# A change to a kernel

A Trainium2 kernel in raw Bass. Each change is traced through the code before it is run; then its result is given, and at the end why.

## The inputs

From the reference program:

~~~python
kernel_name = 'mk_adj_resnorm_d2_adj_512_050c91'
_drawn_inputs = setup_inputs
def setup_inputs(seed: int = 0):
    np.random.seed(seed)
    _w = jnp.asarray
    def _rec_inputs():
        import jax
        import jax.numpy as jnp
        _gk = jax.random.key(seed)
        x = -0.0002928 + 1 * jax.random.normal(jax.random.fold_in(_gk, 1), (3327, 512), jnp.float32)
        _a = jax.random.bernoulli(jax.random.fold_in(_gk, 2), 0.00961827, (3327, 3327))
        _af = _a.astype(jnp.float32)
        adj = _af
        return x, adj
    x, adj = _rec_inputs()
    def _L0_gnn_setup():
        import jax, jax.numpy as jnp
        import numpy as np
        N = 8192
        D = 512
        L = 2
        NEG_SLOPE = 0.01
        def _gat_layer(x, W, adj):
            proj = x @ W
            Wh, Ws = jnp.split(proj, 2, axis=-1)
            scores = Wh @ Ws.T
            a = jax.nn.softmax(scores, axis=-1) * adj
            out = a @ Wh
            out = out + x
            return jax.nn.leaky_relu(out, NEG_SLOPE)
        key = jax.random.key(seed)
        k1, k2, k3 = jax.random.split(key, 3)
        inputs = jax.random.normal(k1, (N, D), dtype=jnp.float32)
        adj = jax.random.randint(k2, (N, N), 0, 2).astype(jnp.float32)
        W_stack = jax.random.normal(k3, (L, D, 2 * D), dtype=jnp.float32) * (1.0 / np.sqrt(D))
        return {'inputs': inputs, 'adj': adj, 'W_stack': W_stack}
    _L0_gnn_all = _L0_gnn_setup()
    _L0_gnn_in = {k: v for k, v in _L0_gnn_all.items() if k in ('W_stack', )}
    del _L0_gnn_all
    def _L1_gnn_setup():
        import jax, jax.numpy as jnp
        import numpy as np
        def _bin_sign(v):
            return jnp.sign(v)
        def _bin_sign_z(v):
            return jnp.maximum(jnp.sign(v), 0.0)
        key = jax.random.key(seed)
        k1, k2, k3 = jax.random.split(key, 3)
        N, D_IN, D_OUT = (8192, 512, 512)
        x = jax.random.normal(k1, (N, D_IN), dtype=jnp.float32)
        support = jax.random.uniform(k2, (N, N), dtype=jnp.float32)
        weight = jax.random.normal(k3, (D_OUT, D_IN), dtype=jnp.float32)
        return {'x': x, 'support': support, 'weight': weight}
    _L1_gnn_all = _L1_gnn_setup()
    _L1_gnn_in = {k: v for k, v in _L1_gnn_all.items() if k in ('weight', )}
    del _L1_gnn_all
    return {
        "x": x,
        "adj": adj,
        "L0_gnn_W_stack": _L0_gnn_in["W_stack"],
        "L1_gnn_weight": _L1_gnn_in["weight"],
    }
def setup_inputs(seed=0):
    import zlib
    import numpy as np
    out = dict(_drawn_inputs(seed))
    spreads = {}
    factors = {}
    for name, (base, spread) in spreads.items():
        noise = np.random.default_rng([zlib.crc32(name.encode()), seed]).standard_normal(out[name].shape)
        drawn = base * np.exp(spread * noise) if base else spread * noise
        out[name] = jnp.asarray(drawn.astype(out[name].dtype))
    for name, factor in factors.items():
        out[name] = (out[name] * factor).astype(out[name].dtype)
    return out
~~~

## The kernel

This version passes the check below. Parts that the changes do not touch are left out, as marked.

~~~python
import math
from contextlib import ExitStack
import concourse.bass as bass
from concourse import mybir
from concourse.alu_op_type import AluOpType as ALU
ACT = mybir.ActivationFunctionType
F32 = mybir.dt.float32
F32R = mybir.dt.float32r
F16 = mybir.dt.float16
BF16 = mybir.dt.bfloat16
U16 = mybir.dt.uint16
U32 = mybir.dt.uint32
AX_X = mybir.AxisListType.X
REDUCE_MAX = bass.bass_isa.ReduceOp.max
P = 128
HI, LO = 0, 1
BANK = 512
# ... lines 18 to 64 left out
def build(nc, N, x, adj, adj_t, w_stack, weight, out):
    NP, D = x.shape
    T = NP // P
    DC = D // P
    J = T // 2
    LAYERS = w_stack.shape[0]
    assert T == 4 * WIDE + 2 and D == BANK
    with ExitStack() as whole:
        def sem(name):
            return whole.enter_context(nc.semaphore(name))
        def keep(name, shape, dt):
            return whole.enter_context(nc.sbuf_tensor(name, shape, dt))
        kept = {
# ... lines 78 to 80 left out
            "evict": keep("evict", [P, T], F32),
            "var_eps": keep("var_eps", [P, T], F32),
# ... lines 83 to 89 stand in the diff
            "exp_done", "masked", "probs_hi", "probs_split", "mixed", "accumulated", "x_used", "rows_done",
            "adj_checked", "pad_zeroed", "weight_loaded", "negative_made", "signs_made", "signs_turned",
            "above", "bits_turned", "sign_products", "products_kept")}
        sems.update({name: [sem(f"{name}{r}") for r in range(count)] for name, count in (
# ... lines 94 to 96 left out
        sems["q_ready"] = [[sem(f"q_ready{b}{n}") for n in range(3)] for b in (0, 1)]
        sems["probs_ready"] = [[sem(f"probs_ready{b}{u}") for u in (0, 1)] for b in range(LAG)]
        dram = {
            "out": out, "x_first": x, "adj": adj, "adj_t": adj_t, "w_stack": w_stack, "weight": weight,
            "x_mid": nc.dram_tensor("x_mid", [NP, D], F32, kind="Internal").ap(),
# ... lines 102 to 107 stand in the diff
            values_at = ceil_div(nc.sbuf_base, 32) * 32
            held = {
                "values": s.enter_context(nc.sbuf_tensor("values", [P, T, 2, D], F16)),
                "keys_t": s.enter_context(nc.sbuf_tensor("keys_t", [P, 2, 7, 2, 2 * WIDE * P], F16)),
                "keys_last": s.enter_context(nc.sbuf_tensor("keys_last", [P, 2, DC, 2 * P], F16)),
                "banks": s.enter_context(nc.psum_tensor("banks", [P, 8, BANK], F32)),
            }
            def small(name, shape, dt):
                return s.enter_context(nc.sbuf_tensor(name, shape, dt))
            def at(offset, name, shape, dt):
                return nc.alloc_sbuf_tensor_at(name, shape, dt, offset=ARENA + offset)
            projects = [project(nc, sems, layer, dram, kept, held, small, at, T, DC, D) for layer in range(LAYERS)]
            held["products_r"] = nc.alloc_sbuf_tensor_at("products_r", [P, T, D], F32R, offset=values_at)
            signs = {}
            binary = binary_layer(nc, sem, sems, LAYERS, dram, kept, held, small, at, signs, T, DC, D)
# ... lines 123 to 156 left out
SCALE, KEY_SCALE_INV2, NEG_INV2, OUT_SCALE, W_SCALE = 0, 1, 2, 3, 4
B12, B11, B21, B22, T1, T2, T3, T4 = range(8)
A11, A12, A21, A22, S1, S2, S3, S4 = range(8)
STEPS = 7
# ... lines 161 to 167 stand in the diff
    if layer == layers - 1 and pair == pairs - 1:
        return ()
    return (0, 2, 4, 5, 6) if layer == 0 and pair >= pairs - 4 else (0, 2, 4, 6)
def casts_of(layer, layers, pairs):
    return sum(len(cast_steps(layer, pair, layers, pairs)) for pair in range(pairs))
ARENA = 150496
AT_W16, AT_X16, AT_X_T, AT_Q_EVEN, AT_KB, AT_VB, AT_SUM_ROWS, AT_KEY_ROWS, AT_X_ROWS = (
# ... lines 175 to 180 stand in the diff
def project(nc, sems, layer, dram, kept, held, small, at, T, DC, D):
    norms2, row_scale, evict = (kept[n] for n in ("norms2", "row_scale", "evict"))
    scales = kept["scales"][:, layer]
    values, keys_t, keys_last, p_rows = (held[n] for n in ("values", "keys_t", "keys_last", "banks"))
# ... lines 185 to 188 left out
        sems[n] for n in ("w_loaded", "w_seen", "w_peak", "w_peak_all", "w_scale_ready", "w_hi", "w_split", "squared",
                          "norm_peak", "norm_all", "row_scale_ready", "evict_ready"))
    x_loaded, x_turned = sems["x_loaded"], sems["x_turned"]
    x_hi, x_lo, rows_made, rows_copied, keys_summed, queries_begun, queries_summed = (
        sems[n] for n in ("x_hi", "x_lo", "rows_made", "rows_copied", "keys_summed", "queries_begun",
                          "queries_summed"))
    keys_hi, keys_lo, values_hi, values_lo, sums_hi, sums_lo = (
        sems[n] for n in ("keys_hi", "keys_lo", "values_hi", "values_lo", "sums_hi", "sums_lo"))
    keys_turned, sums_stored = sems["keys_turned"], sems["sums_stored"]
    mixed, accumulated, scores_read, stored, adj_checked, masked = (
        sems[n] for n in ("mixed", "accumulated", "scores_read", "stored", "adj_checked", "masked"))
    W2 = w_stack.shape[2]
    H = D // 2
    J = T // 2
    PIECES = W2 * DC // D
    FIRST = 4
    LOADS_AHEAD = 8
    first_pair, first_tile = layer * J, layer * T
    earlier_units = 2 * first_pair * STEPS
    early = FIRST if layer == 0 else T - 2
    last_pair = J - 1
    w16 = at(AT_W16, f"w16_p{layer}", [P, 2, DC, W2], F16)
    x16 = at(AT_X16, f"x16_p{layer}", [P, X_RING, 2, D], F16)
    x_t = at(AT_X_T, f"x_t_p{layer}", [P, RING, 2 * DC, P], F16)
# ... lines 213 to 222 left out
    facts = small(f"facts_p{layer}", [P, 24], F32)
    roots = small(f"roots_p{layer}", [P, 2, T], F32)
# ... lines 225 to 227 left out
    if layer == 0:
# ... lines 229 to 234 stand in the diff
        g = first_tile + t
        return 16 * (g // RING + 1)
    def turn_sem(t):
        return x_turned[(first_tile + t) % RING]
# ... lines 239 to 246 left out
    def piece_of(k):
        return k // 2, slice(k % 2 * D, (k % 2 + 1) * D)
    def load_piece(sp, n):
        c, cols = piece_of(n % PIECES)
# ... lines 251 to 257 stand in the diff
        dve.reduce_max(facts[:, 12 + k:13 + k], w_piece[:], AX_X, apply_absolute_value=True).then_inc(w_seen, 1)
    def peak_of_pieces(dve):
        pieces = DC if layer == 0 else PIECES
        dve.wait_ge(w_seen, pieces if layer == 0 else DC + pieces)
        dve.reduce_max(facts[:, 0:1], facts[:, 12:12 + pieces], AX_X).then_inc(w_peak, 1)
# ... lines 263 to 268 stand in the diff
        chain.link(dve.tensor_scalar(facts[:, 2:3], facts[:, 1:2], LEAST_BOUND, None, ALU.max))
        chain.link(dve.reciprocal(facts[:, 3:4], facts[:, 2:3]))
        chain.link(dve.tensor_scalar(facts[:, 4:5], facts[:, 3:4], TOP, None, ALU.mult))
        dve.tensor_tensor(scales[:, W_SCALE:W_SCALE + 1].bitcast(U32), facts[:, 4:5].bitcast(U32),
                          exponent[:, 0:1], ALU.bitwise_and).then_inc(w_scale_ready, 1)
        dve.wait_ge(w_scale_ready, layer + 1)
    def piece_hi(act, k):
        c, cols = piece_of(k)
        act.wait_ge(piece_sem(PIECES + k), landed_piece(PIECES + k))
        act.wait_ge(w_scale_ready, layer + 1)
        act.activation(w16[:, HI, c, cols], w_piece[:], ACT.Copy,
# ... lines 280 to 286 stand in the diff
        bits = spare.bitcast(U32)
# ... lines 288 to 291 left out
    def scale_rows(dve, tiles):
        top_over_root(dve, row_scale[:, tiles], norms2[:, tiles], roots[:, 0, tiles]).then_inc(row_scale_ready, 1)
# ... lines 294 to 327 left out
    def turned(t):
# ... lines 329 to 334 stand in the diff
    def load_x(sp, i):
        if first_pair + i >= RING:
            sp.wait_ge(load_sem(i), landed_load(i) - 16)
        if layer > 0:
            last = (first_pair - 1) * STEPS + min(i // 2, WIDE)
            sp.wait_ge(mixed, 2 * last + 2)
            for u in (0, 1):
                sp.wait_ge(stored[u], 16 * (first_pair - J + i + 1))
        sp.dma_start(x_rows[:, 2 * i:2 * i + 2], pairs_in[i]).then_inc(load_sem(i), 16)
    def turn_x(sp, t):
        sp.wait_ge(x_lo, first_tile + t + 1)
        if t >= RING:
            sp.wait_ge(rows_made, 2 * (first_tile + t - RING + 1))
        sp.dma_start_transpose(turned(t),
                               x16[:, t % X_RING].rearrange("p h d -> p (h d)")).then_inc(turn_sem(t), 16)
# ... lines 350 to 382 left out
    def x_lo_half(dve, t):
        dve.wait_ge(row_scale_ready, row_scales(t))
        dve.wait_ge(x_hi, first_tile + t + 1)
        dve.scalar_tensor_tensor(out=x16[:, t % X_RING, LO], in0=x_rows[:, t],
                                 scalar=row_scale[:, t:t + 1], in1=x16[:, t % X_RING, HI],
                                 op0=ALU.mult, op1=ALU.subtract).then_inc(x_lo, 1)
# ... lines 389 to 443 left out
    def copy_rows(act, t, side):
# ... lines 445 to 453 left out
        else:
# ... lines 455 to 458 left out
            elif i == 0 and layer > 0:
                for u in (0, 1):
# ... lines 461 to 486 stand in the diff
        else:
            load_x(sp, J - 1)
        for i in range(J):
            if i >= 3:
                turn_keys(sp, i - 3)
            if 2 * i >= RING:
# ... lines 493 to 508 left out
    def pool_program(pool):
# ... lines 510 to 523 left out
        pool.wait_ge(norm_peak, layer + 1)
        pool.partition_all_reduce(facts[:, 6:7], facts[:, 5:6], P, REDUCE_MAX).then_inc(norm_all, 1)
        for i in range(last_pair):
            sum_keys(i)
            end_query_sums(pool, i)
# ... lines 529 to 536 stand in the diff
            act.wait_ge(load_sem(t // 2), landed_load(t // 2))
            if n >= 8:
                act.wait_ge(squared, n - 7)
            act.activation(squares[:, n % 8], x_rows[:, t], ACT.Square,
                           accum_out=norms2[:, t:t + 1]).then_inc(squared, 1)
        if layer == 0:
            square_rows(0)
            square_rows(1)
# ... lines 545 to 552 stand in the diff
            for t in range(FIRST + 2, T, 2):
# ... lines 554 to 564 left out
    def dve_program(dve):
        chain.engine = dve
        def square_rows(t):
# ... lines 568 to 577 stand in the diff
            dve.reduce_max(facts[:, 12 + c:13 + c], w_raw[:, c], AX_X,
                           apply_absolute_value=True).then_inc(w_seen, 1)
        if layer == 0:
            dve.wait_ge(squared, 2)
            scale_rows(dve, slice(0, 2))
# ... lines 583 to 595 stand in the diff
            x_lo_half(dve, 2)
            square_rows(FIRST + 1)
            x_lo_half(dve, 3)
            for t in range(FIRST + 3, T, 2):
                square_rows(t)
            dve.wait_ge(squared, 2 + (T - FIRST) // 2)
# ... lines 602 to 611 left out
    def pe_program(pe):
        def make_rows(t, side):
            i, two = t // 2, t % 2
            if i >= 2:
                pe.wait_ge(rows_copied, 4 * (first_pair + i - 1))
# ... lines 617 to 626 stand in the diff
            last.then_inc(rows_made, 1)
        if layer > 0:
            pe.wait_ge(scores_read, first_pair * (4 * WIDE + 2))
# ... lines 630 to 633 left out
    return {"pool": pool_program, "act": act_program, "dve": dve_program, "pe": pe_program, "sp": sp_program,
            "sp_tail": sp_tail, "turn_last_keys": turn_last_keys, "store_last_sums": store_last_sums,
            "sum_last_queries": sum_last_queries, "last_rows": last_rows, "copy_rows": copy_rows,
            "keys_hi_half": keys_hi_half, "values_hi_half": values_hi_half, "sums_hi_half": sums_hi_half,
# ... lines 638 to 644 stand in the diff
def attend(nc, sems, layer, layers, dram, kept, held, small, at, now, ahead, binary, signs, N, T, DC, D):
    norms2, var_eps, adj_low = (kept[n] for n in ("norms2", "var_eps", "adj_low"))
    scales = kept["scales"][:, layer]
    values, keys_t, keys_last, banks = (held[n] for n in ("values", "keys_t", "keys_last", "banks"))
    adj, adj_t, adj_t16, s_rows, x_first = (dram[n] for n in ("adj", "adj_t", "adj_t16", "s_rows", "x_first"))
    last_layer = ahead is None
# ... lines 651 to 654 left out
     probs_split, mixed, accumulated, x_used, rows_done, adj_checked, pad_zeroed) = (
        sems[n] for n in ("products_made", "scores_copied", "scores_read", "shift_ready", "drop_ready", "drop_done",
                          "exp_done", "masked", "probs_hi", "probs_split", "mixed", "accumulated", "x_used",
                          "rows_done", "adj_checked", "pad_zeroed"))
    q_ready, adj_loaded, probs_ready = sems["q_ready"], sems["adj_loaded"], sems["probs_ready"]
    row_loaded, first_loaded, stored = (sems[n] for n in ("row_loaded", "first_loaded", "stored"))
    rows_made, rows_copied, queries_summed, keys_lo, values_lo, sums_lo, keys_turned, sums_stored = (
        sems[n] for n in ("rows_made", "rows_copied", "queries_summed", "keys_lo", "values_lo", "sums_lo",
                          "keys_turned", "sums_stored"))
    own, adj_cast = sems["attend_chain"][layer], sems["adj_cast"]
    products_stored = sems["products_stored"]
# ... lines 666 to 668 left out
        above, bits_turned, sign_products, products_kept = (
            sems[n] for n in ("above", "bits_turned", "sign_products", "products_kept"))
    J = T // 2
# ... lines 672 to 675 left out
    windows = J * STEPS
    passes = ((HI, HI), (HI, LO), (LO, HI))
    pieces = ahead["pieces"] if ahead else 0
    piece_windows = {}
# ... lines 680 to 701 left out
    def late_tiles(w, *after):
        for u, steps in enumerate(after):
            i = (w - steps) // STEPS - 1
            if 0 <= i < J and (w - steps) % STEPS == 0:
                yield 2 * i + u, u
# ... lines 707 to 783 left out
    def sp_program(sp):
# ... lines 785 to 806 left out
        def load_x(i):
            if i == 0:
                sp.wait_ge(values_lo, first_pair + J)
                sp.wait_ge(queries_summed, 2 * (first_pair + J))
            for u in (0, 1):
                if last_layer and i >= 1:
                    sp.wait_ge(x_used, used(i, 0))
                elif first_pair + i >= 1:
                    sp.wait_ge(stored[u], 16 * (first_pair + i))
                t = 2 * i + u
                sp.dma_start(x_rows[:, u], x_in[t * P:(t + 1) * P, :]).then_inc(row_loaded[u], 16)
# ... lines 818 to 836 left out
        for w in range(windows + STEPS + 2):
            i, step = pair_of(w), step_of(w)
            if 0 <= w - 1 < windows:
                turn_probs(w - 1, 0)
                if w < windows:
                    load_adj(w, 1)
# ... lines 843 to 848 stand in the diff
                now["turn_last_keys"](sp)
                if last_layer:
                    sp.wait_ge(rows_made, 2 * T * layers)
# ... lines 852 to 893 left out
    def sign_product(pe, t):
        if t == 0:
            pe.wait_ge(signs_turned, 16 * DC)
        elif t < binary["made_here"]:
            pe.wait_ge(products_kept, t)
        elif t < T - 2:
            pe.wait_ge(scores_read, reads_before(windows - 3 + t % 2) + 4)
        else:
            pe.wait_ge(products_kept, t - 1)
        pe.wait_ge(bits_turned, 16 * (t + 1))
        for c in range(DC):
            last = pe.matmul(sign_bank(t), bits_t[:, c, :], signs_t[:, c], start=(c == 0), stop=(c == DC - 1))
        last.then_inc(sign_products, 1)
    if last_layer:
        signs["sign_product"] = sign_product
    def pe_program(pe):
        def strassen(w, name, q_block, k_block, first):
            cols = slice(step_of(w) * 2 * P, (step_of(w) + 1) * 2 * P)
            for c in range(2):
                for n, (qh, kh) in enumerate(passes):
                    last = pe.matmul(bank(w, name), queries(pair_of(w), q_block, qh, c),
# ... lines 915 to 917 left out
            last.then_inc(products_made, 1)
        def plain(w, name, u):
            for c in range(DC):
                for n, (qh, kh) in enumerate(passes):
                    last = pe.matmul(bank(w, name), queries(pair_of(w), (A11, A12, A21, A22)[2 * u + c // 2], qh, c % 2),
                                     keys_last[:, kh, c, :],
# ... lines 924 to 931 stand in the diff
            if piece == 0:
                if w >= 1:
                    pe.wait_ge(accumulated, through(w - 1, u))
# ... lines 935 to 939 left out
            for j in range(piece * tiles // 2, (piece + 1) * tiles // 2):
                for n, (ph, vh) in enumerate(passes):
                    last = pe.matmul(out_bank(u), probs_t[:, turned_slot(w), u, ph * tiles + j, :],
# ... lines 943 to 956 left out
        for w in range(windows + LAG):
# ... lines 958 to 974 left out
                plain(w, SET_A, 0)
# ... lines 976 to 982 stand in the diff
                    for n in (1, 2):
# ... lines 984 to 995 left out
            for t, u in made_now:
                if t < binary["made_here"]:
# ... lines 998 to 1003 stand in the diff
                pe.wait_ge(scores_read, reads_before(w) + 2)
                strassen(w, SET_E, S4, B22 - 1, False)
    def act_program(act):
        def copy_scores(w, n):
# ... lines 1008 to 1010 left out
            act.wait_ge(products_made, products_before(w) + made)
# ... lines 1012 to 1036 left out
        def keep_product(t):
            act.wait_ge(sign_products, t + 1)
            if t < binary["made_here"]:
                act.wait_ge(stored[t % 2], 16 * (first_pair + t // 2 + 1))
                act.activation(product_rows[:, t % 2], out_bank(1), ACT.Copy).then_inc(products_kept, 1)
            else:
                act.wait_ge(products_made, products_before(windows - STEPS + 2))
                act.activation(binary["home"](t), sign_bank(t).rearrange("p (two n) -> p two n", two=2),
# ... lines 1045 to 1072 stand in the diff
                act.wait_ge(sums_stored, 16 * (first_pair + J))
            if ahead and pieces <= piece_windows.get(w - 1, -1):
                ahead["piece_hi"](act, piece_windows[w - 1] - pieces)
            if ahead and w == windows:
                for t in range(RING):
                    ahead["x_hi_half"](act, t)
# ... lines 1079 to 1087 stand in the diff
            for u in (0, 1):
                n = unit(w, u)
                pool.wait_ge(adj_loaded[n % ADJ_RING], 16 * (n // ADJ_RING + 1))
                pool.wait_ge(exp_done, n + 1)
                piece = row[:, slot(w), u, 0:width(w)]
                pool.tensor_tensor(piece, piece, adj_rows[:, n % ADJ_RING, 0:width(w)],
                                   ALU.mult).then_inc(masked, 1)
            if step_of(w) in cast_steps(layer, pair_of(w), layers, J):
# ... lines 1096 to 1103 stand in the diff
                pool.wait_ge(cast, 16 * casts_of(at_layer, layers, J))
    def dve_program(dve):
# ... lines 1106 to 1213 left out
        def make_signs(q):
            cols = slice(q * D, (q + 1) * D)
# ... lines 1216 to 1223 left out
        for w in range(windows + STEPS + 2):
# ... lines 1225 to 1228 left out
            if w < windows and wide(w):
# ... lines 1230 to 1243 stand in the diff
            for t, u in late_tiles(w, 5, 6) if last_layer else late_tiles(w, 4, 5):
                make_y(t // 2, u)
            if 0 <= w - 1 < windows:
# ... lines 1247 to 1250 left out
            if w < windows and wide(w):
                read_second(w)
            if w == 0:
# ... lines 1254 to 1262 stand in the diff
                make_signs(w - 6)
            if ahead:
                if piece_windows.get(w - 1, pieces) < pieces:
                    ahead["see_piece"](dve, piece_windows[w - 1])
                    if piece_windows[w - 1] == pieces - 1:
# ... lines 1268 to 1274 stand in the diff
                if 0 <= w - windows < RING:
                    ahead["x_lo_half"](dve, w - windows)
            if 0 <= w - LAG < windows:
                accumulate(w - LAG, 1)
    return {"sp": sp_program, "pool": pool_program, "act": act_program, "dve": dve_program, "pe": pe_program,
# ... lines 1280 to 1297 stand in the diff
    y_loaded, out_stored = ([sem(f"{n}{b}_b") for b in (0, 1)] for n in ("y_loaded", "out_stored"))
    adj16_loaded = [sem(f"adj16_loaded{r}_b") for r in range(ADJ16_RING)]
    LINKS = 5
    J = T // 2
# ... lines 1302 to 1305 left out
    units = 2 * layers * J * STEPS
    fragments = keys_t[:].rearrange("p h b c n -> p (h b c) n")
# ... lines 1308 to 1313 stand in the diff
    waited = small("waited_b", [P, 1], F32)
    adj_raw = at(AT_ADJ_RAW, "adj_raw_b", [P, T * P], F32)
    adj_hi = at(AT_ADJ_HI, "adj_hi_b", [P, T * P], F32R)
# ... lines 1317 to 1323 left out
    def adj16(t):
        r = t % ADJ16_RING
# ... lines 1326 to 1332 stand in the diff
        group = GROUPS[g]
        scores_past(sp, group.start // (HOMES // 2))
        for u in (0, 1):
            sp.wait_ge(products_stored[u], 16 * (group.stop // 2 + (group.stop % 2 if u == 0 else 0)))
# ... lines 1337 to 1339 left out
    def load_adj16(sp, t):
        r = t % ADJ16_RING
        if t < ADJ16_RING:
            scores_past(sp, 2 + r // 2)
            if t == 0:
                for layer in range(layers):
                    sp.wait_ge(adj_cast[layer], 16 * casts_of(layer, layers, J))
        else:
            sp.wait_ge(sums_done, t - ADJ16_RING + 1)
        sp.dma_start(adj16(t), adj_t16[t * P:(t + 1) * P, :].rearrange("p (r n) -> p r n", n=F)).then_inc(
# ... lines 1350 to 1361 stand in the diff
        with engine.If(low > 0):
            body()
    def sp_program(sp):
        def split_tiles():
            sp.wait_ge(rows_done, T)
# ... lines 1367 to 1376 left out
    def pe_program(pe):
# ... lines 1378 to 1383 left out
        def add_products(t, ks):
            for k in ks:
                if t < EARLY_TILES:
                    products_there(k)
                last = pe.matmul(out_bank(t).rearrange("p (two n) -> p two n", two=2),
# ... lines 1389 to 1391 left out
        def split_tiles():
            pe.wait_ge(products_wide, 1)
            for t, b in row_tiles(pe, T):
                pe.wait_ge(adj_lo_made, t + 1)
                pe.wait_ge(rows_done, T + t - 1 if from_tile(t, 2) else T)
                for k in range(T):
                    for half in (adj_hi, adj_lo):
                        last = pe.matmul(out_bank(b), half[:, k * P:(k + 1) * P], products_r[:, k, :],
                                         start=(k == 0 and half is adj_hi),
                                         stop=(k == T - 1 and half is adj_lo))
                last.then_inc(sums_done, 1)
# ... lines 1403 to 1416 stand in the diff
        def load_y(t, b):
            if fixed(t):
                act.wait_ge(stored[t % 2], 16 * ((layers - 1) * J + t // 2 + 1))
            else:
                act.wait_ge(stored[b], 16 * layers * J)
# ... lines 1422 to 1451 left out
    def dve_program(dve):
# ... lines 1453 to 1475 left out
        def split_tiles():
# ... lines 1477 to 1481 left out
            for k in range(T):
                last = dve.tensor_copy(products_r[:, k].rearrange("p (two n) -> p two n", two=2), home(k))
# ... lines 1484 to 1487 left out
        dve.wait_ge(roots, 1)
        dve.reciprocal(rstd[:], root[:]).then_inc(rstd_made, 1)
        dve.wait_ge(rstd_made, 1)
        for t in range(T):
            finish_tile(t, t % 2, out_bank(t), 0)
# ... lines 1493 to 1499 stand in the diff
    from concourse.bass_utils import run_bass_kernel_spmd
# ... lines 1501 to 1523 left out
~~~

## The check

Each version is built for the chip and then run in the instruction-level simulator with its race detector on. The run must end, and the outputs must be finite and agree with the reference within bounds. A version can fail by a data race, a semaphore race, a deadlock, NaN or inf, wrong values, a read of memory that it has not written, or a refusal by the build. The simulator fills memory that was never written with NaN and refuses most reads of bytes that still belong to an earlier tile.

## Change 1, to the kernel above

~~~diff
--- before.py
+++ after.py
@@ -83,7 +83,8 @@
             "adj_low": keep("adj_low", [P, 2 * J * STEPS], F32),
         }
         sems = {name: sem(name) for name in (
-            "w_seen", "w_peak", "w_peak_all", "w_scale_ready", "w_hi", "w_split", "squared", "norm_peak",
+            "w_seen", "w_peak", "w_peak_out", "w_peak_in", "w_peak_all", "w_scale_ready", "w_hi", "w_split", "squared",
+            "norm_peak",
             "norm_all", "row_scale_ready", "evict_ready", "x_hi", "x_lo", "rows_made", "rows_copied",
             "keys_summed", "queries_begun", "queries_summed", "keys_hi", "keys_lo", "values_hi", "values_lo",
             "sums_hi", "sums_lo", "sums_stored", "products_made", "scores_copied", "scores_read", "shift_ready", "drop_ready", "drop_done",
@@ -102,6 +103,7 @@
             "centred": nc.dram_tensor("centred", [NP, D], F32, kind="Internal").ap(),
             "adj_t16": nc.dram_tensor("adj_t16", list(adj_t.shape), BF16, kind="Internal").ap(),
             "products": nc.dram_tensor("products_kept", [NP, D], F16, kind="Internal").ap(),
+            "peak_row": nc.dram_tensor("peak_row", [P], F32, kind="Internal").ap(),
             "s_rows": nc.dram_tensor("s_rows", [J * P, 4 * D], F16, kind="Internal").ap(),
         }
         with ExitStack() as s:
@@ -161,7 +163,7 @@
 WIDE = 6
 LAG = 3
 RING, X_RING = 4, 3
-LAST_ROWS = 1
+LAST_ROWS = ((0, 1, 2, 3, 4), (4, 6, 7, 9, 10), (10, 12, 13, 15, 16))
 ADJ_RING, HALF_RING = 3, 3
 CAST_ROWS = 32
 def cast_steps(layer, pair, layers, pairs):
@@ -175,6 +177,7 @@
     0, 16384, 22528, 30720, 38912, 55296, 63488, 67584, 74752)
 AT_ADJ, AT_ROW, AT_Q_ODD, AT_HALVES, AT_W_PIECE, AT_PROBS_T, AT_ACC, AT_SQUARES = (
     AT_X16, AT_X_T, AT_KB, AT_KB + 8192, AT_KB + 14336, AT_VB, AT_KEY_ROWS, AT_KEY_ROWS + 4096)
+AT_PEAKS = AT_KEY_ROWS + 6144
 AT_LAST_KEYS, AT_LAST_SUMS = AT_W16 + 8192, AT_W16 + 12288
 AT_WEIGHT, AT_NEGATIVE, AT_SIGNS = AT_W16, AT_W16 + 8192, AT_W16 + 12288
 AT_SIGNS_T, AT_BITS, AT_BITS_T, AT_WORK = AT_W16, AT_W16 + 4096, AT_W16 + 5120, AT_W16 + 8192
@@ -229,6 +232,8 @@
         w_raw = keys_t[:].rearrange("p h b c n -> p (h b c n)")[:, 0:2 * DC * W2].bitcast(F32)
         w_raw = w_raw.rearrange("p (c n) -> p c n", n=W2)
     else:
+        peak_row, w_peak_out, w_peak_in = dram["peak_row"], sems["w_peak_out"], sems["w_peak_in"]
+        w_peaks = at(AT_PEAKS, f"w_peaks_p{layer}", [P, P], F32)
         w_piece = at(AT_W_PIECE, f"w_piece_p{layer}", [P, D], F32)
     chain = Chain(None, sems["project_chain"][layer])
     def landed_turn(t):
@@ -251,7 +256,7 @@
         if 1 <= n <= PIECES:
             sp.wait_ge(w_seen, DC + n)
         elif n > PIECES:
-            sp.wait_ge(w_split, DC + n - PIECES)
+            sp.wait_ge(w_split, 2 * DC + n - PIECES)
         sp.dma_start(w_piece[:], w_stack[layer, c * P:(c + 1) * P, cols]).then_inc(piece_sem(n), 16)
     def see_piece(dve, k):
         dve.wait_ge(piece_sem(k), landed_piece(k))
@@ -263,6 +268,17 @@
     def spread_w_peak(pool):
         pool.wait_ge(w_peak, layer + 1)
         pool.partition_all_reduce(facts[:, 1:2], facts[:, 0:1], P, REDUCE_MAX).then_inc(w_peak_all, 1)
+    def send_w_peak(sp):
+        sp.wait_ge(w_peak, layer + 1)
+        sp.dma_start(peak_row[:], facts[:, 0:1]).then_inc(w_peak_out, 16)
+    def fetch_w_peaks(sp):
+        sp.wait_ge(w_peak_out, 16)
+        for half in (HI, LO):
+            sp.wait_ge(keys_turned[half], 16 * layer * (J - 1))
+        sp.dma_start(w_peaks[:], peak_row.partition_broadcast(P)).then_inc(w_peak_in, 16)
+    def join_w_peaks(dve):
+        dve.wait_ge(w_peak_in, 16)
+        dve.reduce_max(facts[:, 1:2], w_peaks[:], AX_X).then_inc(w_peak_all, 1)
     def scale_w(dve):
         chain.link(dve.memset(exponent[:], EXPONENT_BITS))
         dve.wait_ge(w_peak_all, layer + 1)
@@ -280,7 +296,7 @@
                        scale=scales[:, W_SCALE:W_SCALE + 1]).then_inc(w_hi, 1)
     def piece_lo(dve, k):
         c, cols = piece_of(k)
-        dve.wait_ge(w_hi, DC + k + 1)
+        dve.wait_ge(w_hi, 2 * DC + k + 1)
         dve.scalar_tensor_tensor(out=w16[:, LO, c, cols], in0=w_piece[:], scalar=scales[:, W_SCALE:W_SCALE + 1],
                                  in1=w16[:, HI, c, cols], op0=ALU.mult, op1=ALU.subtract).then_inc(w_split, 1)
     def top_over_root(dve, out, squared_norms, spare):
@@ -329,6 +345,8 @@
         return x_t_last[:, t - T + 2] if t >= T - 2 else x_t[:, t % RING]
     def keys_made(i):
         return kb[:, 0, 0:4] if i == last_pair else kb[:, i % 2, B11:]
+    def cols_of(side):
+        return slice(D, 2 * D) if side == 0 else slice(0, D)
     def row_bank(t, side):
         i, two = t // 2, t % 2
         return p_rows[:, 3 + 4 * side if i == last_pair else 4 * (i % 2) + 2 * two + side]
@@ -461,26 +479,29 @@
                     act.wait_ge(stored[u], 16 * first_pair)
             into = va[i % 2][:, 2 * two:2 * two + 2]
         act.activation(into, bank, ACT.Copy, scale=evict[:, t:t + 1]).then_inc(rows_copied, 1)
-    def last_rows(pe, t, side, part):
-        if part == 0:
+    def last_rows(pe, k):
+        t, side, c = T - 2 + k // 8, k // 4 % 2, k % 4
+        if c == 0:
             pe.wait_ge(turn_sem(t), landed_turn(t))
             pe.wait_ge(rows_copied, 4 * (first_pair + last_pair - 1 + side) if t == T - 2
                        else 4 * (first_pair + last_pair) + 1 + side)
-        cols = slice(D, 2 * D) if side == 0 else slice(0, D)
-        for c in range(part * DC // 2, (part + 1) * DC // 2):
-            for n, (xh, wh) in enumerate(((HI, HI), (HI, LO), (LO, HI))):
-                last = pe.matmul(row_bank(t, side), turned(t)[:, xh * DC + c, :], w16[:, wh, c, cols],
-                                 start=(c == 0 and n == 0), stop=(c == DC - 1 and n == 2))
-        if part == 1:
+        for n, (xh, wh) in enumerate(((HI, HI), (HI, LO), (LO, HI))):
+            last = pe.matmul(row_bank(t, side), turned(t)[:, xh * DC + c, :], w16[:, wh, c, cols_of(side)],
+                             start=(c == 0 and n == 0), stop=(c == DC - 1 and n == 2))
+        if c == DC - 1:
             last.then_inc(rows_made, 1)
     def sp_program(sp, turn_first_queries):
         if layer == 0:
             load_x(sp, 0)
             for c in range(DC):
                 sp.dma_start(w_raw[:, c], w_stack[layer, c * P:(c + 1) * P, :]).then_inc(w_loaded[c], 16)
-            for i in range(1, LOADS_AHEAD):
+            load_x(sp, 1)
+            turn_x(sp, 0)
+            load_x(sp, 2)
+            turn_x(sp, 1)
+            for i in range(3, LOADS_AHEAD):
                 load_x(sp, i)
-            for t in range(RING):
+            for t in range(2, RING):
                 turn_x(sp, t)
                 for i in range(LOADS_AHEAD + 2 * t, min(LOADS_AHEAD + 2 * t + 2, J)):
                     load_x(sp, i)
@@ -529,8 +550,8 @@
     def sum_last_queries(pool):
         end_query_sums(pool, last_pair)
     def act_program(act):
-        def halve_w(c):
-            act.activation(w16[:, HI, c], w_raw[:, c], ACT.Copy,
+        def halve_w(c, cols):
+            act.activation(w16[:, HI, c, cols], w_raw[:, c, cols], ACT.Copy,
                            scale=scales[:, W_SCALE:W_SCALE + 1]).then_inc(w_hi, 1)
         def square_rows(t):
             n = t if t < 2 else 2 + (t - FIRST) // 2
@@ -545,8 +566,9 @@
             x_hi_half(act, 0)
             x_hi_half(act, 1)
             act.wait_ge(w_scale_ready, layer + 1)
-            for c in range(DC):
-                halve_w(c)
+            for side in (0, 1):
+                for c in range(DC):
+                    halve_w(c, cols_of(side))
             x_hi_half(act, 2)
             square_rows(FIRST)
             x_hi_half(act, 3)
@@ -568,10 +590,11 @@
             dve.wait_ge(load_sem(t // 2), landed_load(t // 2))
             chain.link(dve.tensor_tensor_reduce(dumped, x_rows[:, t], x_rows[:, t], 1.0, 0.0,
                                                 ALU.mult, ALU.add, norms2[:, t:t + 1]))
-        def lo_w(c):
-            dve.wait_ge(w_hi, c + 1)
-            dve.scalar_tensor_tensor(out=w16[:, LO, c], in0=w_raw[:, c],
-                                     scalar=scales[:, W_SCALE:W_SCALE + 1], in1=w16[:, HI, c],
+        def lo_w(c, side):
+            cols = cols_of(side)
+            dve.wait_ge(w_hi, DC * side + c + 1)
+            dve.scalar_tensor_tensor(out=w16[:, LO, c, cols], in0=w_raw[:, c, cols],
+                                     scalar=scales[:, W_SCALE:W_SCALE + 1], in1=w16[:, HI, c, cols],
                                      op0=ALU.mult, op1=ALU.subtract).then_inc(w_split, 1)
         def see_w(c):
             dve.wait_ge(w_loaded[c], 16)
@@ -583,13 +606,14 @@
             see_w(0)
             x_lo_half(dve, 0)
             see_w(1)
-            x_lo_half(dve, 1)
             see_w(2)
             see_w(3)
             peak_of_pieces(dve)
+            x_lo_half(dve, 1)
             scale_w(dve)
-            for c in range(DC):
-                lo_w(c)
+            for side in (0, 1):
+                for c in range(DC):
+                    lo_w(c, side)
             square_rows(2)
             square_rows(3)
             scale_rows(dve, slice(2, FIRST))
@@ -617,10 +641,12 @@
             elif layer > 0 and (two, side) == (1, 1):
                 pe.wait_ge(accumulated, earlier_units - 1 + i)
             out = row_bank(t, side)
-            cols = slice(D, 2 * D) if side == 0 else slice(0, D)
+            cols = cols_of(side)
             for c in range(DC):
-                if t == 0 and side == 0:
-                    pe.wait_ge(w_split, c + 1 if layer == 0 else DC + PIECES)
+                if t == 0 and layer == 0:
+                    pe.wait_ge(w_split, DC * side + c + 1)
+                elif t == 0 and side == 0:
+                    pe.wait_ge(w_split, 2 * DC + PIECES)
                 for n, (xh, wh) in enumerate(((HI, HI), (HI, LO), (LO, HI))):
                     last = pe.matmul(out, x_t[:, t % RING, xh * DC + c, :], w16[:, wh, c, cols],
                                      start=(c == 0 and n == 0), stop=(c == DC - 1 and n == 2))
@@ -638,7 +664,7 @@
             "keys_lo_half": keys_lo_half, "values_lo_half": values_lo_half, "sums_lo_half": sums_lo_half,
             "begin_query_sums": begin_query_sums, "x_turned_of_slot": x_turned_of_slot,
             "load_piece": load_piece, "see_piece": see_piece, "peak_of_pieces": peak_of_pieces,
-            "spread_w_peak": spread_w_peak, "scale_w": scale_w, "piece_hi": piece_hi, "piece_lo": piece_lo,
+            "send_w_peak": send_w_peak, "fetch_w_peaks": fetch_w_peaks, "join_w_peaks": join_w_peaks, "scale_w": scale_w, "piece_hi": piece_hi, "piece_lo": piece_lo,
             "scale_early_rows": scale_early_rows, "load_x": load_x, "turn_x": turn_x, "x_hi_half": x_hi_half,
             "x_lo_half": x_lo_half, "pieces": PIECES, "chain": chain}
 SET_A, SET_B, SET_E = 0, 1, 2
@@ -843,6 +869,12 @@
                 turn_probs(w - 1, 1)
                 if w + 1 < windows:
                     load_adj(w + 1, 0)
+            if ahead and piece_windows.get(w - 3, -1) == pieces - 1:
+                ahead["send_w_peak"](sp)
+            if ahead and piece_windows.get(w - 5, -1) == pieces - 1:
+                ahead["fetch_w_peaks"](sp)
+            if last_layer and w == 5:
+                binary["gather_low_bits"](sp)
             if w in piece_windows:
                 ahead["load_piece"](sp, piece_windows[w])
             if w == 3:
@@ -924,8 +956,9 @@
                                      start=(c == 0 and n == 0), stop=(c == DC - 1 and n == 2))
             last.then_inc(products_made, 1)
         def mix(w, u, piece):
-            if LAST_ROWS <= w + LAG < LAST_ROWS + 2:
-                now["last_rows"](pe, T - 2 + w + LAG - LAST_ROWS, u, piece)
+            if w + LAG < LAG:
+                for k in range(*LAST_ROWS[w + LAG][2 * u + piece:2 * u + piece + 2]):
+                    now["last_rows"](pe, k)
             if not 0 <= w < windows:
                 return
             tiles = key_tiles(w)
@@ -976,7 +1009,7 @@
             for t, u in made_now:
                 if t < binary["made_here"]:
                     pe.wait_ge(accumulated, through(w - LAG - 1, 1))
-                sign_product(pe, t)
+                    sign_product(pe, t)
             mix(w - LAG, 0, 0)
             if w < windows and wide(w):
                 if step == 0:
@@ -998,6 +1031,9 @@
                     pe.wait_ge(products_kept, t + 1)
             mix(w - LAG, 1, 0)
             mix(w - LAG, 1, 1)
+            for t, u in made_now:
+                if t >= binary["made_here"]:
+                    sign_product(pe, t)
             if w < windows and wide(w):
                 pe.wait_ge(scores_copied, copies_before(w) + 3)
                 strassen(w, SET_A, A22, T4 - 1, False)
@@ -1045,28 +1081,32 @@
                                ACT.Copy).then_inc(products_kept, 1)
         for w in range(windows + STEPS + 2):
             copy_scores(w, 0)
-            for t, u in late_tiles(w, 7, 8) if last_layer else ():
-                keep_product(t)
+            if last_layer and w < windows:
+                for t, u in late_tiles(w, 7, 8):
+                    keep_product(t)
             if 0 <= w - 1 < windows:
                 exps(w - 1)
             copy_scores(w, 1)
             if w == 0:
                 now["keys_hi_half"](act, J - 2)
-            if LAST_ROWS <= w < LAST_ROWS + 2:
-                now["copy_rows"](act, T - 2 + w - LAST_ROWS, 0)
+            if w == 2:
+                now["copy_rows"](act, T - 1, 0)
             if 0 <= w - 1 < windows:
                 halve(w - 1, 0)
                 halve(w - 1, 1)
             copy_scores(w, 2)
             if w == 0:
                 now["sums_hi_half"](act, J - 2)
-            if LAST_ROWS <= w < LAST_ROWS + 2:
-                now["copy_rows"](act, T - 2 + w - LAST_ROWS, 1)
-            if w == LAST_ROWS + 1:
+            if w < LAG:
+                now["copy_rows"](act, T - 2 + w // 2, (w + 1) // 2)
+            if w == 2:
                 now["keys_hi_half"](act, J - 1)
-            if w == LAST_ROWS + 2:
+            if w == 3:
                 now["values_hi_half"](act, J - 1)
                 now["sums_hi_half"](act, J - 1)
+            if last_layer and w >= windows:
+                for t, u in late_tiles(w, 7, 8):
+                    keep_product(t)
             if ahead and w == STEPS:
                 for half in (HI, LO):
                     act.wait_ge(keys_turned[half], 16 * (layer + 1) * (J + 1))
@@ -1079,9 +1119,7 @@
     def pool_program(pool):
         casts = sum(casts_of(before, layers, J) for before in range(layer))
         for w in range(windows):
-            if last_layer and w == 3:
-                binary["spread_low_bits"](pool)
-            if w == LAST_ROWS + 1:
+            if w == 2:
                 now["sum_last_queries"](pool)
             if step_of(w) == WIDE and valid(w) < width(w):
                 pool.wait_ge(pad_zeroed, first_pair + pair_of(w) + 1)
@@ -1096,8 +1134,6 @@
                 n, casts = casts, casts + 1
                 pool.dma_start(adj_t16[n * CAST_ROWS:(n + 1) * CAST_ROWS, :],
                                adj_t[n * CAST_ROWS:(n + 1) * CAST_ROWS, :]).then_inc(adj_cast[layer], 16)
-            if ahead and piece_windows.get(w - 2, -1) == pieces - 1:
-                ahead["spread_w_peak"](pool)
         if last_layer:
             assert casts * CAST_ROWS == T * P
             for at_layer, cast in enumerate(adj_cast):
@@ -1230,14 +1266,14 @@
                 read_first(w)
             if w == 0:
                 now["keys_lo_half"](dve, J - 2)
-            if w == LAST_ROWS + 2:
+            if w == 3:
                 now["begin_query_sums"](dve, J - 1)
             if not last_layer and 0 <= w - 1 < windows:
                 check_adj(w - 1, 0)
                 check_adj(w - 1, 1)
             if last_layer and w == 2:
                 binary["find_low_bits"](dve)
-            if last_layer and w == 5:
+            if last_layer and w == 8:
                 binary["note_low_bits"](dve)
             if i >= 1 and step == 3 and i <= J:
                 add_rows(i - 1)
@@ -1254,9 +1290,9 @@
                 now["sums_lo_half"](dve, J - 2)
             if 0 <= w - 1 < windows:
                 split(w - 1, 1)
-            if w == LAST_ROWS + 2:
+            if w == 3:
                 now["keys_lo_half"](dve, J - 1)
-            if w == LAST_ROWS + 3:
+            if w == 4:
                 now["values_lo_half"](dve, J - 1)
                 now["sums_lo_half"](dve, J - 1)
             if last_layer and 0 <= w - 6 < DC:
@@ -1268,7 +1304,8 @@
                         ahead["peak_of_pieces"](dve)
                 elif w - 1 in piece_windows:
                     ahead["piece_lo"](dve, piece_windows[w - 1] - pieces)
-                if piece_windows.get(w - 3, -1) == pieces - 1:
+                if piece_windows.get(w - 7, -1) == pieces - 1:
+                    ahead["join_w_peaks"](dve)
                     ahead["scale_w"](dve)
                 if w == windows - 2:
                     ahead["scale_early_rows"](dve)
@@ -1280,18 +1317,18 @@
             "turn_first_queries": turn_first_queries}
 AT_Y_IN, AT_WORK_B, AT_Y_ROWS = AT_W16 + 12288, AT_Q_EVEN, AT_Q_EVEN + 4096
 AT_ADJ_RAW, AT_ADJ_HI, AT_ADJ_LO = AT_KB, AT_KB + 13312, AT_KB + 26624
-ADJ16_RING, OUT_RING, EARLY_TILES = 8, 4, 4
+ADJ16_RING, OUT_RING, EARLY_TILES = 8, 6, 5
 def binary_layer(nc, sem, sems, layers, dram, kept, held, small, at, signs, T, DC, D):
     var_eps, adj_low = kept["var_eps"], kept["adj_low"]
     products_r, keys_t, banks = (held[n] for n in ("products_r", "keys_t", "banks"))
     centred, products_in, adj_t, adj_t16, out = (dram[n] for n in ("centred", "products", "adj_t", "adj_t16", "out"))
-    above, products_made, products_kept, scores_read, accumulated, stored, products_stored, adj_cast = (
+    above, products_made, products_kept, scores_read, accumulated, stored, products_stored, adj_cast, keys_turned = (
         sems[n] for n in ("above", "products_made", "products_kept", "scores_read", "accumulated", "stored",
-                          "products_stored", "adj_cast"))
-    names = ("roots", "rstd_made", "low_bits_found", "low_bits_max",
+                          "products_stored", "adj_cast", "keys_turned"))
+    names = ("roots", "rstd_made", "low_bits_found", "low_bits_gathered", "low_bits_max",
              "low_bits_ready", "adj_hi_made", "adj_lo_made", "sums_done", "var_made", "std_made",
              "rows_done", "dve_chain", "products_wide", "adj_loaded")
-    (roots, rstd_made, low_bits_found, low_bits_max,
+    (roots, rstd_made, low_bits_found, low_bits_gathered, low_bits_max,
      low_bits_ready, adj_hi_made, adj_lo_made, sums_done, var_made, std_made,
      rows_done, own, products_wide, adj_loaded) = (sem(f"{n}_b") for n in names)
     products_loaded = [sem(f"products_loaded{i}_b") for i in range(3)]
@@ -1308,6 +1345,7 @@
     root = small("root_b", [P, T], F32)
     rstd = small("rstd_b", [P, T], F32)
     flag = small("flag_b", [P, 2], F32)
+    low_row = at(AT_PEAKS, "low_row_b", [P, P], F32)
     has_low = small("has_low_b", [P, 1], mybir.dt.int32)
     stats = small("stats_b", [P, 2, 8], F32)
     std = small("std_b", [P, 2, 4], F32)
@@ -1326,7 +1364,7 @@
         at_row, step = T // 2 * (r % 2), 2 + r // 2
         return fragments[:, at_row:at_row + T // 2, step * F:(step + 1) * F].bitcast(BF16)
     def out_bank(t):
-        return banks[:, (0, 1, 4, 5)[t % OUT_RING]]
+        return banks[:, (0, 1, 4, 5, 3, 7)[t % OUT_RING]]
     def scores_past(sp, step):
         sp.wait_ge(products_made, (layers * J - 1) * (7 * WIDE + 2) + 7 * (step + 1))
     def load_products(sp, g):
@@ -1350,12 +1388,16 @@
             adj16_loaded[r], 16)
     def find_low_bits(dve):
         dve.reduce_max(flag[:, 0:1], adj_low[:], AX_X).then_inc(low_bits_found, 1)
-    def spread_low_bits(pool):
-        pool.wait_ge(low_bits_found, 1)
-        pool.partition_all_reduce(flag[:, 1:2], flag[:, 0:1], P, REDUCE_MAX).then_inc(low_bits_max, 1)
+    def gather_low_bits(sp):
+        sp.wait_ge(low_bits_found, 1)
+        for turned in keys_turned:
+            sp.wait_ge(turned, 16 * (layers * (J + 1) - 2))
+        sp.dma_start(low_row[0:1], flag[:, 0:1]).then_inc(low_bits_gathered, 16)
     def note_low_bits(dve):
+        dve.wait_ge(low_bits_gathered, 16)
+        dve.reduce_max(flag[0:1, 1:2], low_row[0:1], AX_X).then_inc(low_bits_max, 1)
         dve.wait_ge(low_bits_max, 1)
-        dve.tensor_copy(has_low[:], flag[:, 1:2]).then_inc(low_bits_ready, 1)
+        dve.tensor_copy(has_low[0:1], flag[0:1, 1:2]).then_inc(low_bits_ready, 1)
     def if_low_bits(engine, body):
         engine.wait_ge(low_bits_ready, 1)
         low = engine.value_load(has_low[0:1, 0:1], min_val=0, max_val=LOW_BITS)
@@ -1403,14 +1445,17 @@
         pe.wait_ge(scores_read, layers * J * (4 * WIDE + 2))
         for t in range(EARLY_TILES):
             pe.wait_ge(adj16_loaded[t], 16)
+            if t == 4:
+                pe.wait_ge(accumulated, units)
             add_products(t, range(T - 2))
-            if t in (1, 2):
-                signs["sign_product"](pe, T - 3 + t)
+            if t in (2, 3):
+                signs["sign_product"](pe, T - 4 + t)
         for t in range(EARLY_TILES):
             add_products(t, (T - 2, T - 1)).then_inc(sums_done, 1)
         for t in range(EARLY_TILES, T):
             pe.wait_ge(adj16_loaded[t % ADJ16_RING], 16 * (t // ADJ16_RING + 1))
-            pe.wait_ge(rows_done, t - OUT_RING + 1)
+            if t >= OUT_RING:
+                pe.wait_ge(rows_done, t - OUT_RING + 1)
             add_products(t, range(T)).then_inc(sums_done, 1)
         if_low_bits(pe, split_tiles)
     def act_program(act):
@@ -1493,7 +1538,7 @@
         if_low_bits(dve, split_tiles)
     return {"sp": sp_program, "pe": pe_program, "act": act_program, "dve": dve_program, "home": home,
             "made_here": MADE_HERE, "load_products": load_products, "load_adj16": load_adj16,
-            "find_low_bits": find_low_bits, "spread_low_bits": spread_low_bits, "note_low_bits": note_low_bits}
+            "find_low_bits": find_low_bits, "gather_low_bits": gather_low_bits, "note_low_bits": note_low_bits}
 def kernel(x, adj, L0_gnn_W_stack, L1_gnn_weight):
     import numpy as np
     import concourse.bacc as bacc
~~~

### Trace

1. The diff, in order.
- New semaphores `w_peak_out`, `w_peak_in` and DRAM row `peak_row` [128] F32.
- `LAST_ROWS` becomes a 3x5 table.
- `AT_PEAKS = AT_KEY_ROWS + 6144` holds `w_peaks` and `low_row` ([128,128] F32, 512 B per partition).
- `load_piece` and `piece_lo` count `2 * DC` instead of `DC`.
- New `send_w_peak`, `fetch_w_peaks`, `join_w_peaks` replace the Pool spread for the ahead layer.
- `last_rows(pe, k)` works in 16 chunks into banks 3 and 7.
- `sp_program` of `project` reorders the layer-0 loads and transposes.
- `halve_w` and `lo_w` go by side; `x_lo_half(dve, 1)` moves after `peak_of_pieces`.
- `make_rows` waits `w_split` per side.
- In `attend`: SP sends, fetches and gathers; PE moves late sign products after the mixes; ACT moves `copy_rows` and late `keep_product`; Pool loses its spreads; DVE notes low bits at w = 8 and scales W at piece window + 7.
- In `binary_layer`: `OUT_RING` 6 with banks 3 and 7, `EARLY_TILES` 5, `gather_low_bits` through a DMA.

2. Sizes. x has 3327 rows, and `T == 4 * WIDE + 2` gives T = 26, J = 13. D = 512, DC = 4, two layers, PIECES = 8. `FIRST = 4`, `LOADS_AHEAD = 8`, `RING = 4`; the diff leaves these three alone.

3. `AT_PEAKS`. Key rows start at 67584 and x rows at 74752, so 7168 B lie between. The new tile covers 6144 to 6656, inside that gap. Does it overwrite key rows still being transposed? `fetch_w_peaks` waits `keys_turned` at 16 * 1 * 12 and `gather_low_bits` at 16 * (2 * 14 - 2) = 416. Whether the two last-key transposes, issued at w = 3, can contribute to 416 early depends on `turn_last_keys`, which is left out. The Trainium skill's DMA page warns that a later DMA's increments can fill a shared count, so this stays a possible but unproven fault.

4. Weight halves in layer 0. ACT increments `w_hi` 8 times (2 sides by 4), and DVE `lo_w` waits `DC * side + c + 1`, from 1 to 8. `w_split` reaches 8. PE at t = 0 waits `DC * side + c + 1`: side 0 uses 1 to 4, side 1 uses 5 to 8, the same order as the writers. Layer 1 adds 8 pieces, giving 16, which is `2 * DC + PIECES`. `piece_lo` with k = 0 waits 9. The counts agree.

5. `last_rows`. Loop w = 0 gives slices (0,1), (1,2), (2,3), (3,4); w = 1 gives 4-5, 6, 7-8, 9; w = 2 gives 10-11, 12, 13-14, 15. All 16 chunks occur once. Chunk 8 waits for the copy of tile 24 side 0, which ACT makes at w = 0; chunk 12 waits for tile 24 side 1, made at w = 1. ACT's `T - 2 + w // 2`, `(w + 1) // 2` gives (24,0), (24,1), (25,1), with (25,0) inserted earlier in w = 2. The sequence is in order.

6. Layer-0 input loads. The old SP code issued `load_x` 0, then 1 to 7, then in `for t in range(RING)` the pairs `range(LOADS_AHEAD + 2 * t, min(LOADS_AHEAD + 2 * t + 2, J))`: t = 0 gives 8, 9; t = 1 gives 10, 11; t = 2 gives 12; t = 3 gives none. All 13 pairs were loaded.

7. The new code issues `load_x(sp, 0)`, the weights, `load_x(sp, 1)`, `turn_x(sp, 0)`, `load_x(sp, 2)`, `turn_x(sp, 1)`, then pairs 3 to 7. Then comes `for t in range(2, RING)`, with the inner range still `LOADS_AHEAD + 2 * t`. At t = 2 it gives `range(12, 13)`, pair 12; at t = 3 it gives `range(14, 13)`, empty. Are pairs 8, 9, 10, 11 issued elsewhere? The two extracted transposes carry no inner loads, and the printed layer-0 branch has no other `load_x`. The old branch already loaded every pair once, so a left-out line loading them as well would have been a duplicate there. Pairs 8 to 11 are missing.

8. First effect. Before that, do the new transposes get through? `turn_x(sp, 0)` needs `x_lo` 1: ACT squares tiles 0 and 1 from pair 0, DVE scales and runs `x_lo_half(dve, 0)`. `turn_x(sp, 1)` needs `x_lo` 2, after the four weight chunks already issued. `turn_x(sp, 2)` needs `x_lo` 3, fed by `square_rows(2)` and `square_rows(3)` from pair 1 and by the `w_hi` chain, whose peak still passes through Pool in layer 0. SP reaches `load_x(sp, 12)`.

9. There `first_pair + i >= RING` holds, so SP executes `sp.wait_ge(load_sem(i), landed_load(i) - 16)`. That wait stands for the previous load on the same ring semaphore, pair 8 with RING = 4. `load_sem` and `landed_load` are left out, but the guard and the minus 16 fix this reading. Pairs 0 and 4 have given that semaphore 32; pair 12's predecessor would have made it 48. Nothing issues pair 8, and SP, which alone issues these loads, is the waiter.

10. Could it resolve without that reading? ACT and DVE in layer 0 run `square_rows` over t from 4 to 25, each waiting `landed_load(t // 2)`. Tile 16 belongs to pair 8, which never lands, so its norm never completes. `dve.wait_ge(squared, 2 + (T - FIRST) // 2)` = 13 then stays unmet, and so do the row scales. Either way the layer does not progress.

11. Remaining places, briefly. In `binary_layer`, tile 4 uses bank 3 after `accumulated` at `units`, and tile 5 uses bank 7 after the same wait in PE order. DVE scales W at piece window + 7, while ACT's `piece_hi` waits for that scale in its own windows; the spacing lies in left-out lines, so nothing rests on it. The [128,1] to [1,128] DMA has equal element counts; the Trainium skill does not say whether the builder takes the differing shapes.

12. Weighing. The missing loads of pairs 8 to 11 stop SP in layer 0 on every schedule, before any `attend` code matters. The `keys_turned` doubt is later and only possible. The forecast is a hang.

Verdict before the run: it deadlocks (chance of passing: 3 in 100).

### Result

The version deadlocked.

~~~text
DeadlockException: Deadlock detected!
simulate(): machine quiescent with 54 timeline(s) still parked — deadlock:
  core 0 I-131: parked on SemWait { wait: SyncWait { sync_type: semaphore, id: 155, ant_name: Some("x_loaded0"), wait_mode: sem_ge_imm, wait_value: Some(48), wait_reg: None }, receive_overhead_ns: 0 }
  core 0 I-17897: parked on SemWait { wait: SyncWait { sync_type: semaphore, id: 162, ant_name: Some("x_turned3"), wait_mode: sem_ge_imm, wait_value: Some(16), wait_reg: None }, receive_overhead_ns: 29 }
~~~

## Trying a fix

Step 7 found it: pairs 8 to 11 lost their `load_x` when turns 0 and 1 left the loop. Step 9 matches I-131: pair 12 waits `x_loaded0` for 48, but pairs 0 and 4 give 32. `turn_x(sp, 3)` follows, so `x_turned3` never reaches 16.

~~~diff
--- before.py
+++ after.py
@@ -500,5 +500,5 @@
             load_x(sp, 2)
             turn_x(sp, 1)
-            for i in range(3, LOADS_AHEAD):
+            for i in range(3, LOADS_AHEAD + 4):
                 load_x(sp, i)
             for t in range(2, RING):
~~~

Pairs 3 to 11 now follow turn 1, and turn 2 still brings pair 12. Each pair is loaded once; pair 8 lifts `x_loaded0` to 48. Loads 8 to 11 wait only for loads already issued and write rows of their own, so no cycle or extra space arises. The hang hid everything later: the `keys_turned` waits for 192 and 416, the new peak and low-bit transfers, and six output banks remain untested. Chance of passing: 66 in 100.

The patched version passed the check.

The run confirms that the lost loads were the fault: the same check passes with the one range extended, though it was not run on a chip. The patch cures it and gives up no line of the change; `turn_x(sp, 2)` now only follows pairs 8 to 11 in SP's order. Assigning I-131 to pair 12's wait is a reading: the message names no engine, and `square_rows` for tiles 16 and 17 would ask for the same count. That count rests on left-out lines of `load_sem` and `landed_load`.

## Why change 1 failed

The rule comes from the code: a wait for at least a count cannot end when the program holds too few increments for it. Before the change, the trips t = 0 and t = 1 of the turning loop issued pairs 8 to 11, so the later waits had their increments. A chip would hang too (not run), since the increments are absent from the program.

The trace in hindsight. The forecast was right, and by the real cause. Steps 7 and 9 decided it, and they hold: the inner range recounted for t = 2 and t = 3, then the missing predecessor on the ring.

Step 9 inferred `load_sem` and `landed_load`, whose lines are left out; the message's semaphore and count fit that reading. Step 10's fallback rests on the same lines; its wait for tile 16 asks for the same count, so the message's first line fits both. The second line favours step 9: `x_turned3` at 16 is the turn of tile 3, which `turn_x(sp, 3)` issues only after `load_x(sp, 12)`, so its absence fits SP stopping at pair 12.

Step 3's `keys_turned` doubt: the patched version keeps `gather_low_bits` unchanged and passed the check, so no race was reported there; that settles nothing for a chip. Step 11's shape doubt: instructions were built and simulated, so the [128,1] to [1,128] copy was accepted.

To carry over. When the first trips of a loop are peeled off or moved, list every index the old inner range issued and check that each is still issued exactly once, above all where later waits count those issues on a ring of semaphores.
